# A change to a kernel

A Trainium2 kernel in Tile. Each change is traced through the code before it is run; then its result is given, and at the end why.

## The inputs

The reference program's inputs, by name, type and shape:

~~~text
L0_attn_x: float32 [16, 512, 128]
L0_attn_qkv_w: float32 [384, 128]
L0_attn_qkv_b: float32 [384]
L0_attn_proj_w: float32 [128, 128]
L0_attn_proj_b: float32 [128]
L0_ffn_router_w: float32 [160, 128]
L0_ffn_expert_bias: float32 [160]
L0_ffn_w_gate: float32 [160, 64, 128]
L0_ffn_w_down: float32 [160, 128, 64]
L0_ffn_w_gate_shared: float32 [64, 128]
L0_ffn_w_down_shared: float32 [128, 64]
L0_c: float32 [16, 128]
L0_wmod: float32 [128, 768]
~~~

## The kernel

This version passes the check below. Parts that the changes do not touch are left out, as marked.

~~~python
from contextlib import ExitStack
from itertools import chain
from types import SimpleNamespace
import concourse.bass as bass
import concourse.tile as tile
from concourse import mybir
from concourse._compat import with_exitstack
FP = mybir.dt.float32
BF = mybir.dt.bfloat16
I32 = mybir.dt.int32
AF = mybir.ActivationFunctionType
ALU = mybir.AluOpType
AX = mybir.AxisListType
PSUM = bass.MemoryType.PSUM
SA, CA, GA, SB, CB, GB = range(6)
NB = 16
S = 512
D = 128
P = 128
NBLK = S // P
H = 16
HD = 8
HP = 32
NG = H * HP // P
E = 160
I = 64
NC = E * I // P
NGR = 4
GB_ = NB // NGR
TB = GB_ * NBLK
TOPK = 8
NK = TOPK * TB + NC - 1
FAR = 1e30
TINY = 1e-30
EPS = 1e-5
TOPK_EPS = 1e-9
ROUTED = 2.5
SCALE = HD ** -0.5
OFF = [sum(S - P * a for a in range(i)) for i in range(NBLK + 1)]
@with_exitstack
def block_kernel(ctx: ExitStack, tc: tile.TileContext, t: dict, out: bass.AP):
    nc = tc.nc
    const = ctx.enter_context(tc.tile_pool(name="const", bufs=1))
    stats = ctx.enter_context(tc.tile_pool(name="stats", bufs=4))
    early = ExitStack()
    early_pool = early.enter_context(tc.tile_pool(name="early", bufs=1))
    def load(name, shape, dt=FP, rows=False, pool=const):
        dst = pool.tile(shape, dt, tag=name, name=name)
        nc.sync.dma_start(out=dst, in_=t[name].partition_broadcast(P) if rows else t[name])
        return dst
    x = const.tile([P, NB * NBLK, D], FP, tag="x", name="x")
    def load_x(eng, b):
        eng.dma_start(
            out=x[:, b * NBLK : (b + 1) * NBLK, :],
            in_=t["x"][b].rearrange("(n p) d -> p n d", p=P),
        )
    load_x(nc.gpsimd, 0)
    cT = load("cT", [D, NB])
    wmod = load("wmod", [D, 6 * D], pool=early_pool)
    c = SimpleNamespace(
        ident=load("ident", [P, P]),
        wqkv=load("wqkvT", [D, 3 * D], pool=early_pool),
        bqkv=load("bqkv", [P, 3 * D], rows=True, pool=early_pool),
        cos=load("cos", [P, NBLK, HD], pool=early_pool),
        sin=load("sin", [P, NBLK, HD], pool=early_pool),
        mask_q=load("mask_q", [P, P], pool=early_pool),
        mask_k=load("mask_k", [P, P], pool=early_pool),
    )
    for b in range(1, NB):
        load_x(nc.sync if b % 2 else nc.gpsimd, b)
    c.wproj = load("wprojT", [D, D], pool=early_pool)
    c.bproj = load("bproj", [D, 1])
    c.wrout = load("wroutT", [D, E])
    c.bias_e = load("bias_e", [P, E], rows=True)
    c.wgs = load("wgsT", [D, I])
    c.wds = load("wdsT", [I, D])
    c.bias_p = load("bias_p", [NC, 2])
    c.onesb = load("onesb", [P, P], BF)
    c.ones = load("ones", [P, 1])
    c.earlier = load("earlier", [P, P], BF)
    c.pairs = load("pairs", [NC, 2, NC])
    c.spread = load("spread", [NC, 2, E])
    c.blocks = load("blocks", [P, NK])
    c.slots = load("slots", [P, NK])
    c.wg = const.tile([D, NC, P + 2], FP, tag="wg", name="wg")
# ... lines 86 to 90 left out
    zeros = early_pool.tile([P, 1, D], FP, tag="zeros", name="zeros")
    nc.gpsimd.memset(zeros, 0.0)
    for rows in xg:
# ... lines 94 to 96 left out
    eps = const.tile([P, 1], FP, tag="eps", name="eps")
    nc.vector.memset(eps, EPS)
    mod = const.tile([D, 6, NB], FP, tag="mod", name="mod")
    with tc.tile_pool(name="pmod", bufs=1, space=PSUM) as pp, tc.tile_pool(
        name="smod", bufs=1
    ) as sp:
        sc = sp.tile([D, NB], FP)
        nc.scalar.activation(sc, cT, AF.Silu)
        pm = pp.tile([D, 6, NB], FP)
# ... lines 106 to 112 left out
        for k in (GA, GB):
            g = mod[:, k, :]
            sign = sp.tile([D, NB], FP)
            nc.vector.tensor_scalar(sign, g, 0.0, 2.0, ALU.is_ge, ALU.mult)
            nc.vector.tensor_scalar(sign, sign, 1.0, None, ALU.subtract)
            mag = sp.tile([D, NB], FP)
# ... lines 119 to 122 left out
    stat1 = const.tile([P, NB * NBLK, 2], FP, tag="stat1", name="stat1")
    stat2 = const.tile([P, NB * NBLK, 2], FP, tag="stat2", name="stat2")
    def moments(stat, n):
        six = stats.tile([P, 6], FP, tag="six", name="six")
        nc.vector.bn_stats(six, x[:, n, :])
        nc.vector.bn_aggr(stat[:, n, :], six)
    def invert(stat, sl):
        nc.scalar.activation(stat[:, sl, 1], stat[:, sl, 1], AF.Sqrt, bias=eps)
        nc.vector.reciprocal(stat[:, sl, 1], stat[:, sl, 1])
    def normalized(pool, stat, n):
        xn = pool.tile([P, D], FP, tag="xn", name="xn", bufs=4)
        nc.vector.tensor_scalar(
            xn, x[:, n, :], stat[:, n, 0:1], stat[:, n, 1:2], ALU.subtract, ALU.mult
        )
        return xn
    def first_statistics(blocks):
        for n in range(blocks.start, blocks.stop):
            moments(stat1, n)
        invert(stat1, blocks)
    first_statistics(slice(0, NBLK))
    attention(tc, c, x, mod, (stat1, stat2), (first_statistics, moments, normalized))
    early.close()
    invert(stat2, slice(0, NB * NBLK))
    experts(tc, c, t, x, mod, stat2, (xg, yg), out)
def drain(steps):
    for _ in steps:
        pass
def attention(tc, c, x, mod, statistics, normalization):
# ... lines 151 to 153 left out
    with ExitStack() as ctx:
        sb = ctx.enter_context(tc.tile_pool(name="attn", bufs=2))
        pads = ctx.enter_context(tc.tile_pool(name="pads", bufs=1))
        ps = ctx.enter_context(tc.tile_pool(name="attn_ps", bufs=1, space=PSUM))
        def bank2():
            return ps.tile([P, 2, S], FP, tag="s", name="s", bufs=3)
        kpad = pads.tile([P, NBLK, H, HP], FP, tag="kpad", name="kpad")
        qpads = [
            pads.tile([P, NBLK, H, HP], FP, tag=f"qpad{i}", name=f"qpad{i}") for i in range(2)
        ]
        vpads = [
            pads.tile([P, NBLK, H, HP], FP, tag=f"vpad{i}", name=f"vpad{i}") for i in range(2)
        ]
        for n, pad in enumerate((kpad, qpads[0], vpads[0], qpads[1], vpads[1])):
            (nc.gpsimd if n % 2 else nc.vector).memset(pad, 0.0)
        for pad in (kpad, *vpads):
            nc.gpsimd.memset(pad[:, :, :, HD : HD + 1], 1.0)
        def masked(sc, mask):
            nc.vector.tensor_tensor(sc, sc, mask.unsqueeze(1).broadcast_to([P, 2, P]), ALU.add)
        kTs, qTs = {}, {}
        def prepare(b):
            n0 = b * NBLK
            xns = [normalized(sb, stat1, n0 + j) for j in range(NBLK)]
            yield
            pt = bank2()
            for j in range(NBLK):
                nc.tensor.transpose(pt[:, 0, j * P : (j + 1) * P], xns[j], c.ident)
            hT = sb.tile([D, S], FP, tag="hT", name="hT")
            nc.vector.tensor_scalar(
                hT, pt[:, 0, :], mod[:, CA, b : b + 1], mod[:, SA, b : b + 1], ALU.mult, ALU.add
            )
            yield
            qpad, v = qpads[b % 2], vpads[b % 2]
            for half in range(2):
                js = slice(2 * half, 2 * half + 2)
                pq = bank2()
                for jj in range(2):
                    j = 2 * half + jj
                    nc.tensor.matmul(
                        pq[:, jj, 0 : 3 * D],
                        lhsT=hT[:, j * P : (j + 1) * P],
                        rhs=c.wqkv,
# ... lines 196 to 198 left out
                qk = sb.tile([P, 2, 2 * H, HD], FP, tag="qk", name="qk")
                nc.vector.tensor_tensor(
                    qk.rearrange("p j h d -> p j (h d)"),
                    pq[:, :, 0 : 2 * D],
                    c.bqkv[:, 0 : 2 * D].unsqueeze(1).broadcast_to([P, 2, 2 * D]),
                    ALU.add,
                )
                nc.vector.tensor_tensor(
                    v[:, js, :, 0:HD],
                    pq[:, :, 2 * D : 3 * D].rearrange("p j (h d) -> p j h d", d=HD),
                    c.bqkv[:, 2 * D : 3 * D]
                    .rearrange("p (h d) -> p h d", d=HD)
                    .unsqueeze(1)
                    .broadcast_to([P, 2, H, HD]),
                    ALU.add,
                )
                yield
                ra = sb.tile([P, 2, 2 * H, HD], FP, tag="ra", name="ra", bufs=1)
                rb = sb.tile([P, 2, 2 * H, HD], FP, tag="rb", name="rb", bufs=1)
                nc.gpsimd.tensor_tensor(
                    ra, qk, c.cos[:, js, :].unsqueeze(2).broadcast_to([P, 2, 2 * H, HD]), ALU.mult
                )
                lo, hi = slice(0, HD // 2), slice(HD // 2, HD)
                for to, of in ((lo, hi), (hi, lo)):
                    nc.vector.tensor_tensor(
                        rb[:, :, :, to],
                        qk[:, :, :, of],
                        c.sin[:, js, to].unsqueeze(2).broadcast_to([P, 2, 2 * H, HD // 2]),
                        ALU.mult,
                    )
                nc.vector.tensor_tensor(
                    qpad[:, js, :, 0:HD], ra[:, :, 0:H, :], rb[:, :, 0:H, :], ALU.add
                )
                nc.gpsimd.tensor_tensor(
                    kpad[:, js, :, 0:HD], ra[:, :, H:, :], rb[:, :, H:, :], ALU.add
                )
                yield
            for g in range(NG):
                kT = kTs[b, g] = sb.tile([P, S], FP, tag="kT", name="kT", bufs=6)
                qT = qTs[b, g] = sb.tile([P, S], FP, tag="qT", name="qT", bufs=5)
                pt = bank2()
                for side, pad in ((0, kpad), (1, qpad)):
                    for j in range(NBLK):
                        nc.tensor.transpose(
                            pt[:, side, j * P : (j + 1) * P],
                            pad[:, j, 4 * g : 4 * g + 4, :].rearrange("p h d -> p (h d)"),
                            c.ident,
                        )
                nc.scalar.copy(kT, pt[:, 0, :])
                nc.vector.tensor_copy(qT, pt[:, 1, :])
                yield
        def maxima(b, g):
            kT, qT, qpad = kTs[b, g], qTs[b, g], qpads[b % 2]
            for j in range(NBLK):
                n = P * (j + 1)
                for pr in range(2):
                    sc = bank2()
                    for a in range(2):
                        r = HP * (2 * pr + a)
                        nc.tensor.matmul(
                            sc[:, a, 0:n],
                            lhsT=qT[r : r + HD, j * P : (j + 1) * P],
                            rhs=kT[r : r + HD, 0:n],
                            start=True,
                            stop=True,
                        )
                    masked(sc[:, :, n - P : n], c.mask_q)
                    h = 4 * g + 2 * pr
                    nc.vector.tensor_reduce(
                        qpad[:, j, h : h + 2, HD], sc[:, :, 0:n], AX.X, ALU.max, negate=True
                    )
        def shifted(b, g):
            pt = bank2()
            for j in range(NBLK):
                nc.tensor.transpose(
                    pt[:, 0, j * P : (j + 1) * P],
                    qpads[b % 2][:, j, 4 * g : 4 * g + 4, :].rearrange("p h d -> p (h d)"),
                    c.ident,
                )
            qm = sb.tile([P, S], FP, tag="qm", name="qm")
            nc.scalar.copy(qm, pt[:, 0, :])
            return qm
        def exponentials(b, g, pr, qm):
            kT = kTs[b, g]
            pT = sb.tile([P, 2, OFF[NBLK]], FP, tag="pT", name="pT")
            for i in range(NBLK):
                n = S - P * i
                sc = bank2()
                for a in range(2):
                    r = HP * (2 * pr + a)
                    nc.tensor.matmul(
                        sc[:, a, 0:n],
                        lhsT=kT[r : r + HD + 1, i * P : (i + 1) * P],
                        rhs=qm[r : r + HD + 1, i * P : S],
                        start=True,
                        stop=True,
                    )
                masked(sc[:, :, 0:P], c.mask_k)
                nc.scalar.activation(
                    pT[:, :, OFF[i] : OFF[i] + n], sc[:, :, 0:n], AF.Exp, scale=SCALE
                )
            return pT
        def weighted(b, g, pr, pT, av):
            v = vpads[b % 2]
            for i in range(NBLK):
                for a in range(2):
                    r = 2 * pr + a
                    nc.tensor.matmul(
                        av[HP * r : HP * (r + 1), i * P : S],
                        lhsT=v[:, i, 4 * g + r, :],
                        rhs=pT[:, a, OFF[i] : OFF[i + 1]],
                        start=(i == 0),
                        stop=(i == NBLK - 1),
                    )
        def collect(g, av, att):
            avs = sb.tile([P, S], FP, tag="avs", name="avs")
            nc.scalar.copy(avs, av)
            yield
            pt = bank2()
            for j in range(NBLK):
                nc.tensor.transpose(
                    pt[:, 0, j * P : (j + 1) * P], avs[:, j * P : (j + 1) * P], c.ident
                )
            wide = pt[:, 0, :].rearrange("p (j h d) -> p j h d", j=NBLK, d=HP)
            rs = sb.tile([P, NBLK, P // HP], FP, tag="rs", name="rs")
            nc.vector.reciprocal(rs, wide[:, :, :, HD])
            n = HD * P // HP
            nc.vector.tensor_tensor(
                att[:, :, g * n : (g + 1) * n].rearrange("p j (h d) -> p j h d", d=HD),
                wide[:, :, :, 0:HD],
                rs.unsqueeze(3).broadcast_to([P, NBLK, P // HP, HD]),
                ALU.mult,
            )
            yield
        def project(b, att):
            n0 = b * NBLK
            pt = bank2()
            for j in range(NBLK):
                nc.tensor.transpose(pt[:, 0, j * P : (j + 1) * P], att[:, j, :], c.ident)
            aT = sb.tile([D, S], FP, tag="aT", name="aT")
            nc.scalar.copy(aT, pt[:, 0, :])
            yield
            py = bank2()
            nc.tensor.matmul(py[:, 0, :], lhsT=c.wproj, rhs=aT, start=True, stop=True)
            yT = sb.tile([D, S], FP, tag="yT", name="yT")
            nc.vector.tensor_scalar(
                yT, py[:, 0, :], c.bproj, mod[:, GA, b : b + 1], ALU.add, ALU.mult
            )
            yield
            pt = bank2()
            for j in range(NBLK):
                nc.tensor.transpose(
                    pt[:, 0, j * P : (j + 1) * P], yT[:, j * P : (j + 1) * P], c.ident
                )
            xb = x[:, n0 : n0 + NBLK, :]
            nc.vector.tensor_tensor(
                xb, xb, pt[:, 0, :].rearrange("p (j d) -> p j d", d=D), ALU.add
            )
            for j in range(NBLK):
                moments(stat2, n0 + j)
            yield
        drain(prepare(0))
        first_statistics(slice(NBLK, NB * NBLK))
        ending = iter(())
        for b in range(NB):
            coming = prepare(b + 1) if b + 1 < NB else iter(())
            att = sb.tile([P, NBLK, D], FP, tag="att", name="att")
            maxima(b, 0)
            for g in range(NG):
                qm = shifted(b, g)
                if g + 1 < NG:
                    maxima(b, g + 1)
                next(ending, None)
                av = ps.tile([P, S], FP, tag="av", name="av", bufs=2)
                last = None
                for pr in range(2):
                    pT = exponentials(b, g, pr, qm)
                    if last is not None:
                        weighted(b, g, *last, av)
                    last = (pr, pT)
                    next(ending, None)
                    next(coming, None)
                weighted(b, g, *last, av)
                next(coming, None)
                ended = collect(g, av, att)
                next(ended)
                ending = chain(ending, ended)
            drain(coming)
            ending = chain(ending, project(b, att))
        drain(ending)
def experts(tc, c, t, x, mod, stat2, slots, out):
    nc = tc.nc
    with ExitStack() as ctx:
        wp = ctx.enter_context(tc.tile_pool(name="moew", bufs=1))
        gp = ctx.enter_context(tc.tile_pool(name="group", bufs=2))
        sb = ctx.enter_context(tc.tile_pool(name="moe", bufs=2))
        ps = ctx.enter_context(tc.tile_pool(name="moe_ps", bufs=2, space=PSUM))
        def bank(shape=None, dt=FP):
            return ps.tile(shape or [P, S], dt, tag="m", name="m", bufs=4)
        wd = wp.tile([P, NC, D], FP, tag="wd", name="wd")
        for k in range(8):
            sl = slice(k * NC // 8, (k + 1) * NC // 8)
            nc.sync.dma_start(out=wd[:, sl, :], in_=t["wdT"][:, sl, :])
        class Group:
            def __init__(self, g):
                self.g = g
                self.h = gp.tile([P, TB, D], FP, tag="h", name="h")
                self.gate = gp.tile([P, GB_, D], FP, tag="gate", name="gate", bufs=3)
                self.scale = gp.tile([P, TB], FP, tag="scale", name="scale", bufs=3)
                self.idx = gp.tile([P, TB, 8], I32, tag="idx", name="idx", bufs=3)
                self.shift = gp.tile([P, NK, 2], FP, tag="shift", name="shift")
                self.pid = gp.tile([1, NK], I32, tag="pid", name="pid")
                self.m = gp.tile([P, TB, E], BF, tag="m", name="m", bufs=1)
                self.before = gp.tile([P, TB + 1, E], BF, tag="before", name="before", bufs=1)
                self.xg, self.yg = (pair[g % 2] for pair in slots)
        def route(gr, i):
# ... lines 415 to 427 left out
            row = sb.tile([P, 2, D], FP, tag="row", name="row")
# ... lines 429 to 446 left out
            hT = sb.tile([D, S], FP, tag="hT", name="hT", bufs=1)
            nc.scalar.copy(hT, pt)
            yield
            prob = sb.tile([P, NBLK, E], FP, tag="prob", name="prob", bufs=1)
# ... lines 451 to 469 left out
            top = sb.tile([P, NBLK, 8], FP, tag="top", name="top")
# ... lines 471 to 495 left out
            us = sb.tile([I, S], FP, tag="sh", name="us", bufs=1)
# ... lines 497 to 508 left out
            sh = sb.tile([P, NBLK, D], FP, tag="sh", name="sh", bufs=1)
# ... lines 510 to 518 left out
        def place(gr):
# ... lines 520 to 529 left out
            num = gp.tile([NC, 6], FP, tag="num", name="num", bufs=1)
            whole = gp.tile([NC, 1], I32, tag="whole", name="whole", bufs=1)
# ... lines 532 to 545 left out
            edge = gp.tile([NC, 2], FP, tag="edge", name="edge", bufs=1)
# ... lines 547 to 560 left out
            first = gp.tile([P, E], FP, tag="first", name="first", bufs=1)
            nc.vector.tensor_scalar(first, pb, 1.0, None, ALU.add)
            yield
            ended = gp.tile([NC, NK], FP, tag="ended", name="ended", bufs=1)
            nc.vector.tensor_scalar(ended, c.blocks[:NC, :], edge[:, 1:2], None, ALU.is_ge)
            of = gp.tile([NC, NK], FP, tag="of", name="of", bufs=1)
# ... lines 567 to 572 left out
            lim = gp.tile([P, 2, NK], FP, tag="lim", name="lim", bufs=1)
# ... lines 574 to 596 left out
            for u in range(TB // 2):
# ... lines 598 to 608 left out
                key = sb.tile([P, 2, E], FP, tag="key", name="key", bufs=1)
# ... lines 610 to 613 left out
                eight = sb.tile([P, 2, 8], FP, tag="eight", name="eight")
# ... lines 615 to 635 left out
        NQ = (NK + 3) // 4
        class Quad:
            def __init__(self, gr, q):
                self.gr, self.q = gr, q
                self.n = min(4, NK - 4 * q)
                self.w = self.n * P
                self.rows = slice(4 * q * P, (4 * q + self.n) * P)
            def load(self):
                self.xs = sb.tile([P, 4, D], FP, tag="xs", name="xs", bufs=3)
                nc.sync.dma_start(
                    out=self.xs[:, : self.n, :],
                    in_=self.gr.xg[self.rows, :].rearrange("(n p) d -> p n d", p=P),
                )
            def turn(self):
# ... lines 650 to 659 left out
                self.xT = sb.tile([P, S], FP, tag="xT", name="xT")
                nc.vector.tensor_copy(self.xT[:, : self.w], pt[:, : self.w])
            def up(self):
                n = self.n
                pu = ps.tile([P, 4, 256], FP, tag="u", name="u", bufs=2)
# ... lines 665 to 672 left out
                z = sb.tile([P, 4, 2], FP, tag="z", name="z", bufs=3)
                zi = sb.tile([P, 4, 2], FP, tag="zi", name="zi", bufs=3)
# ... lines 675 to 681 left out
                self.u = sb.tile([P, 4, P + 2], FP, tag="su", name="su")
# ... lines 683 to 689 left out
            def back(self):
                pt = bank()
                for j in range(self.n):
                    nc.tensor.transpose(pt[:, j * P : (j + 1) * P], self.u[:, j, 0:P], c.ident)
                self.hT = sb.tile([P, S], FP, tag="hwT", name="hwT")
                nc.scalar.copy(self.hT[:, : self.w], pt[:, : self.w])
            def down(self):
# ... lines 697 to 705 left out
                y = sb.tile([P, 4, D], FP, tag="y", name="y")
# ... lines 707 to 711 left out
        def combine(gr, i):
            b = gr.g * GB_ + i
            n0, t0 = b * NBLK, i * NBLK
            o = sb.tile([P, NBLK, D], FP, tag="o", name="o", bufs=1)
            for j in range(NBLK):
                got = sb.tile([P, 8, D], FP, tag="got", name="got")
# ... lines 718 to 727 left out
                s = sb.tile([P, D], FP, tag="s", name="s")
# ... lines 729 to 740 left out
        def compute(gr, beside):
            quads = [Quad(gr, q) for q in range(NQ)]
            for i in range(-2, NQ + 3):
                for stage, q in (("load", i + 2), ("turn", i), ("up", i - 1), ("back", i - 2), ("down", i - 3)):
                    if 0 <= q < NQ:
                        getattr(quads[q], stage)()
                next(beside, None)
            drain(beside)
        def arrive(gr):
            for i in range(GB_):
                yield from route(gr, i)
# ... lines 752 to 754 left out
        groups.append(Group(1))
        drain(arrive(groups[1]))
        beside = [place(groups[1])]
        for g in range(NGR):
            if g + 2 < NGR:
                groups.append(Group(g + 2))
                beside.append(arrive(groups[g + 2]))
            compute(groups[g], chain(*beside))
            beside = [chain(*(combine(groups[g], i) for i in range(GB_)))]
            if g + 2 < NGR:
                beside.append(place(groups[g + 2]))
        drain(chain(*beside))
_OUT = (NB, S, D)
def _constants():
    import ml_dtypes
    import numpy as np
    bf = ml_dtypes.bfloat16
    half = HD // 2
    freqs = np.float32(1.0) / np.float32(10000.0) ** (
        np.arange(half, dtype=np.float32) / np.float32(half)
    )
    angles = np.arange(S, dtype=np.float32)[:, None] * freqs[None, :].astype(np.float32)
    cos, sin = np.cos(angles), np.sin(angles)
    by_block = lambda a: np.ascontiguousarray(
        a.reshape(NBLK, P, HD).transpose(1, 0, 2).astype(np.float32)
    )
    above = np.triu(np.ones((P, P), np.float32), k=1) * np.float32(-1e30)
    pair, expert = np.arange(NC), np.arange(E)
    slot, block = np.arange(P), np.arange(NK)
    return {
        "cos": by_block(np.concatenate([cos, cos], -1)),
        "sin": by_block(np.concatenate([-sin, sin], -1)),
        "ident": np.eye(P, dtype=np.float32),
        "onesb": np.ones((P, P), bf),
        "ones": np.ones((P, 1), np.float32),
        "earlier": np.triu(np.ones((P, P)), k=1).astype(bf),
        "pairs": np.stack(
            [pair[:, None] < pair[None, :], pair[:, None] <= pair[None, :]], 1
        ).astype(np.float32),
        "spread": np.stack(
            [pair[:, None] == expert // 2, (pair[:, None] == expert // 2) & (expert % 2 == 1)], 1
        ).astype(np.float32),
        "blocks": np.tile(block.astype(np.float32), (P, 1)),
        "slots": (slot[:, None] + P * block[None, :]).astype(np.float32),
        "mask_q": above,
        "mask_k": above.T,
    }
def kernel(**inputs):
    import numpy as np
    import concourse.bacc as bacc
    from concourse.bass_utils import run_bass_kernel_spmd
    a = {k.removeprefix("L0_"): np.asarray(v) for k, v in inputs.items()}
    arrays = {
        "x": a["attn_x"],
        "cT": a["c"].T,
        "wmod": a["wmod"],
        "wqkvT": a["attn_qkv_w"].T,
        "bqkv": a["attn_qkv_b"],
        "wprojT": a["attn_proj_w"].T,
        "bproj": a["attn_proj_b"].reshape(D, 1),
        "wroutT": a["ffn_router_w"].T,
        "bias_e": a["ffn_expert_bias"],
        "wgsT": a["ffn_w_gate_shared"].T,
        "wdsT": a["ffn_w_down_shared"].T,
        "bias_p": a["ffn_expert_bias"].reshape(NC, 2),
        "wgT": np.concatenate(
            [
                a["ffn_w_gate"].transpose(2, 0, 1).reshape(D, NC, P),
                a["ffn_router_w"].T.reshape(D, NC, 2),
            ],
            -1,
        ),
        "wdT": a["ffn_w_down"].transpose(0, 2, 1).reshape(NC, P, D).transpose(1, 0, 2),
    }
    arrays |= _constants()
    nc = bacc.Bacc("TRN2", target_bir_lowering=False, num_devices=1)
    given, aps = {}, {}
    for name, v in arrays.items():
        v = np.ascontiguousarray(v)
        given[f"in_{name}"] = v
        aps[name] = nc.dram_tensor(
            f"in_{name}", v.shape, mybir.dt.from_np(v.dtype), kind="ExternalInput"
        ).ap()
    out = nc.dram_tensor("out", _OUT, FP, kind="ExternalOutput").ap()
    with tile.TileContext(nc) as tc:
        block_kernel(tc, aps, out)
    r = run_bass_kernel_spmd(nc, [given], core_ids=[0])
    return r.results[0]["out"]
~~~

## The check

Each version is built for the chip and then run in the instruction-level simulator with its race detector on. The run must end, and the outputs must be finite and agree with the reference within bounds. A version can fail by a data race, a semaphore race, a deadlock, NaN or inf, wrong values, a read of memory that it has not written, or a refusal by the build. The simulator fills memory that was never written with NaN and refuses most reads of bytes that still belong to an earlier tile. Tile gives a tile its slot at its first write; tiles of one tag take their slots in the order in which the code first writes them, while other ready work may be reordered; a deadlock over slots is found when the kernel is built.

## Change 1, to the kernel above

~~~diff
--- before.py
+++ after.py
@@ -21,7 +21,11 @@
 H = 16
 HD = 8
 HP = 32
-NG = H * HP // P
+GH = P // HP
+NG = H // GH
+NREP = 4
+MROW = 96
+VW = 168
 E = 160
 I = 64
 NC = E * I // P
@@ -59,12 +63,14 @@
     wmod = load("wmod", [D, 6 * D], pool=early_pool)
     c = SimpleNamespace(
         ident=load("ident", [P, P]),
-        wqkv=load("wqkvT", [D, 3 * D], pool=early_pool),
-        bqkv=load("bqkv", [P, 3 * D], rows=True, pool=early_pool),
-        cos=load("cos", [P, NBLK, HD], pool=early_pool),
-        sin=load("sin", [P, NBLK, HD], pool=early_pool),
-        mask_q=load("mask_q", [P, P], pool=early_pool),
-        mask_k=load("mask_k", [P, P], pool=early_pool),
+        wqk=load("wqk", [D, 2, 2, D], pool=early_pool),
+        bqk=load("bqk", [D, 2, 2], pool=early_pool),
+        wv=load("wvT", [D, D], pool=early_pool),
+        bv=load("bv", [P, D], rows=True, pool=early_pool),
+        turn=load("turn", [D, 2, S], pool=early_pool),
+        identb=load("identb", [P, P], BF, pool=early_pool),
+        mask_q=load("mask_q", [P, P], BF, pool=early_pool),
+        mask_k=load("mask_k", [P, P], BF, pool=early_pool),
     )
     for b in range(1, NB):
         load_x(nc.sync if b % 2 else nc.gpsimd, b)
@@ -147,6 +153,8 @@
 def drain(steps):
     for _ in steps:
         pass
+def heads_of(v):
+    return v[:, :, 0 : H * (HD + 1)].rearrange("p n (h e) -> p n h e", e=HD + 1)
 def attention(tc, c, x, mod, statistics, normalization):
     nc = tc.nc
     stat1, stat2 = statistics
@@ -157,169 +165,179 @@
         ps = ctx.enter_context(tc.tile_pool(name="attn_ps", bufs=1, space=PSUM))
         def bank2():
             return ps.tile([P, 2, S], FP, tag="s", name="s", bufs=3)
-        kpad = pads.tile([P, NBLK, H, HP], FP, tag="kpad", name="kpad")
-        qpads = [
-            pads.tile([P, NBLK, H, HP], FP, tag=f"qpad{i}", name=f"qpad{i}") for i in range(2)
-        ]
-        vpads = [
-            pads.tile([P, NBLK, H, HP], FP, tag=f"vpad{i}", name=f"vpad{i}") for i in range(2)
-        ]
-        for n, pad in enumerate((kpad, qpads[0], vpads[0], qpads[1], vpads[1])):
-            (nc.gpsimd if n % 2 else nc.vector).memset(pad, 0.0)
-        for pad in (kpad, *vpads):
-            nc.gpsimd.memset(pad[:, :, :, HD : HD + 1], 1.0)
-        def masked(sc, mask):
-            nc.vector.tensor_tensor(sc, sc, mask.unsqueeze(1).broadcast_to([P, 2, P]), ALU.add)
-        kTs, qTs = {}, {}
+        def bank(shape=None, dt=FP):
+            return ps.tile(shape or [P, S], dt, tag="o", name="o", bufs=1)
+        reps = []
+        for i in range(NREP):
+            pair = [
+                pads.tile([P, GH, S], BF, tag=f"{side}rep{i}", name=f"{side}rep{i}")
+                for side in "qk"
+            ]
+            for n, rep in enumerate(pair):
+                (nc.vector if (i + n) % 2 else nc.gpsimd).memset(rep, 0.0)
+            nc.gpsimd.memset(pair[1][MROW : MROW + 3], 1.0)
+            reps.append(pair)
+        vs = [pads.tile([P, NBLK, VW], FP, tag=f"v{i}", name=f"v{i}") for i in range(3)]
+        for v in vs:
+            nc.gpsimd.memset(v, 0.0)
+            nc.gpsimd.memset(heads_of(v)[:, :, :, HD : HD + 1], 1.0)
+        parts = [tc.dram_tile([2, 3, D, S], BF, name=f"parts{i}") for i in range(3)]
         def prepare(b):
             n0 = b * NBLK
             xns = [normalized(sb, stat1, n0 + j) for j in range(NBLK)]
             yield
-            pt = bank2()
-            for j in range(NBLK):
-                nc.tensor.transpose(pt[:, 0, j * P : (j + 1) * P], xns[j], c.ident)
+            pt = bank()
+            for j in range(NBLK):
+                nc.tensor.transpose(pt[:, j * P : (j + 1) * P], xns[j], c.ident)
             hT = sb.tile([D, S], FP, tag="hT", name="hT")
-            nc.vector.tensor_scalar(
-                hT, pt[:, 0, :], mod[:, CA, b : b + 1], mod[:, SA, b : b + 1], ALU.mult, ALU.add
+            nc.scalar.activation(
+                hT, pt, AF.Identity, bias=mod[:, SA, b : b + 1], scale=mod[:, CA, b : b + 1]
             )
             yield
-            qpad, v = qpads[b % 2], vpads[b % 2]
-            for half in range(2):
-                js = slice(2 * half, 2 * half + 2)
+            rot = []
+            for n in range(2):
                 pq = bank2()
-                for jj in range(2):
-                    j = 2 * half + jj
+                for side in range(2):
                     nc.tensor.matmul(
-                        pq[:, jj, 0 : 3 * D],
-                        lhsT=hT[:, j * P : (j + 1) * P],
-                        rhs=c.wqkv,
+                        pq[:, side, :],
+                        lhsT=c.wqk[:, n, side, :],
+                        rhs=hT,
                         start=True,
                         stop=True,
                     )
-                qk = sb.tile([P, 2, 2 * H, HD], FP, tag="qk", name="qk")
-                nc.vector.tensor_tensor(
-                    qk.rearrange("p j h d -> p j (h d)"),
-                    pq[:, :, 0 : 2 * D],
-                    c.bqkv[:, 0 : 2 * D].unsqueeze(1).broadcast_to([P, 2, 2 * D]),
-                    ALU.add,
-                )
-                nc.vector.tensor_tensor(
-                    v[:, js, :, 0:HD],
-                    pq[:, :, 2 * D : 3 * D].rearrange("p j (h d) -> p j h d", d=HD),
-                    c.bqkv[:, 2 * D : 3 * D]
-                    .rearrange("p (h d) -> p h d", d=HD)
-                    .unsqueeze(1)
-                    .broadcast_to([P, 2, H, HD]),
-                    ALU.add,
-                )
-                yield
-                ra = sb.tile([P, 2, 2 * H, HD], FP, tag="ra", name="ra", bufs=1)
-                rb = sb.tile([P, 2, 2 * H, HD], FP, tag="rb", name="rb", bufs=1)
-                nc.gpsimd.tensor_tensor(
-                    ra, qk, c.cos[:, js, :].unsqueeze(2).broadcast_to([P, 2, 2 * H, HD]), ALU.mult
-                )
-                lo, hi = slice(0, HD // 2), slice(HD // 2, HD)
-                for to, of in ((lo, hi), (hi, lo)):
-                    nc.vector.tensor_tensor(
-                        rb[:, :, :, to],
-                        qk[:, :, :, of],
-                        c.sin[:, js, to].unsqueeze(2).broadcast_to([P, 2, 2 * H, HD // 2]),
+                r = sb.tile([P, 2, S], FP, tag="rot", name="rot")
+                for side in range(2):
+                    nc.vector.scalar_tensor_tensor(
+                        r[:, side, :],
+                        pq[:, side, :],
+                        c.bqk[:, n, side : side + 1],
+                        c.turn[:, n, :],
+                        ALU.add,
                         ALU.mult,
                     )
-                nc.vector.tensor_tensor(
-                    qpad[:, js, :, 0:HD], ra[:, :, 0:H, :], rb[:, :, 0:H, :], ALU.add
-                )
-                nc.gpsimd.tensor_tensor(
-                    kpad[:, js, :, 0:HD], ra[:, :, H:, :], rb[:, :, H:, :], ALU.add
-                )
+                rot.append(r)
                 yield
-            for g in range(NG):
-                kT = kTs[b, g] = sb.tile([P, S], FP, tag="kT", name="kT", bufs=6)
-                qT = qTs[b, g] = sb.tile([P, S], FP, tag="qT", name="qT", bufs=5)
-                pt = bank2()
-                for side, pad in ((0, kpad), (1, qpad)):
-                    for j in range(NBLK):
-                        nc.tensor.transpose(
-                            pt[:, side, j * P : (j + 1) * P],
-                            pad[:, j, 4 * g : 4 * g + 4, :].rearrange("p h d -> p (h d)"),
-                            c.ident,
-                        )
-                nc.scalar.copy(kT, pt[:, 0, :])
-                nc.vector.tensor_copy(qT, pt[:, 1, :])
-                yield
-        def maxima(b, g):
-            kT, qT, qpad = kTs[b, g], qTs[b, g], qpads[b % 2]
-            for j in range(NBLK):
-                n = P * (j + 1)
-                for pr in range(2):
-                    sc = bank2()
-                    for a in range(2):
-                        r = HP * (2 * pr + a)
-                        nc.tensor.matmul(
-                            sc[:, a, 0:n],
-                            lhsT=qT[r : r + HD, j * P : (j + 1) * P],
-                            rhs=kT[r : r + HD, 0:n],
-                            start=True,
-                            stop=True,
-                        )
-                    masked(sc[:, :, n - P : n], c.mask_q)
-                    h = 4 * g + 2 * pr
-                    nc.vector.tensor_reduce(
-                        qpad[:, j, h : h + 2, HD], sc[:, :, 0:n], AX.X, ALU.max, negate=True
-                    )
-        def shifted(b, g):
-            pt = bank2()
+            pv = bank([P, NBLK, D])
+            for j in range(NBLK):
+                nc.tensor.matmul(
+                    pv[:, j, :], lhsT=hT[:, j * P : (j + 1) * P], rhs=c.wv, start=True, stop=True
+                )
+            nc.vector.tensor_tensor(
+                heads_of(vs[b % 3])[:, :, :, 0:HD],
+                pv.rearrange("p j (h d) -> p j h d", d=HD),
+                c.bv.rearrange("p (h d) -> p h d", d=HD)
+                .unsqueeze(1)
+                .broadcast_to([P, NBLK, H, HD]),
+                ALU.add,
+            )
+            yield
+            r, t = rot
+            nc.gpsimd.tensor_tensor(r, r, t, ALU.add)
+            yield
+            three = sb.tile([P, 2, 3, S], BF, tag="three", name="three")
+            nc.scalar.copy(three[:, :, 0, :], r)
+            nc.vector.tensor_tensor(r, r, three[:, :, 0, :], ALU.subtract)
+            yield
+            nc.scalar.copy(three[:, :, 1, :], r)
+            nc.vector.tensor_tensor(three[:, :, 2, :], r, three[:, :, 1, :], ALU.subtract)
+            nc.sync.dma_start(
+                out=parts[b % 3].rearrange("s i p t -> p s i t"), in_=three
+            )
+            yield
+        def fetch(gg):
+            b, g = divmod(gg, NG)
+            gs = slice(GH * HD * g, GH * HD * (g + 1))
+            of = parts[b % 3][:, :, gs, :].rearrange("s i (d h) t -> s i d (h t)", h=GH)
+            q, k = (rep.rearrange("r h t -> r (h t)") for rep in reps[gg % NREP])
+            for i in range(3):
+                r = slice(3 * HD * i, 3 * HD * (i + 1))
+                nc.sync.dma_start(
+                    out=q[r], in_=of[0, i].unsqueeze(0).broadcast_to([3, HD, GH * S])
+                )
+                nc.sync.dma_start(out=k[r], in_=of[1])
+        mins = {}
+        def maxima(gg, j, pr):
+            q, k = reps[gg % NREP]
+            n = P * (j + 1)
+            sc = bank2()
+            for a in range(2):
+                h = 2 * pr + a
+                nc.tensor.matmul(
+                    sc[:, a, 0:n],
+                    lhsT=q[0:MROW, h, j * P : (j + 1) * P],
+                    rhs=k[0:MROW, h, 0:n],
+                    start=True,
+                    stop=False,
+                )
+                nc.tensor.matmul(
+                    sc[:, a, n - P : n], lhsT=c.identb, rhs=c.mask_q, start=False, stop=True
+                )
+            if gg not in mins:
+                mins[gg] = sb.tile([P, NBLK, GH], FP, tag="mins", name="mins", bufs=3)
+            nc.vector.tensor_reduce(
+                mins[gg][:, j, 2 * pr : 2 * pr + 2], sc[:, :, 0:n], AX.X, ALU.max, negate=True
+            )
+        def shift(gg):
+            m = mins.pop(gg)
+            ms = sb.tile([P, NBLK, 3, GH], BF, tag="ms", name="ms")
+            nc.vector.tensor_copy(ms[:, :, 0, :], m)
+            nc.vector.tensor_tensor(m, m, ms[:, :, 0, :], ALU.subtract)
+            nc.vector.tensor_copy(ms[:, :, 1, :], m)
+            nc.vector.tensor_tensor(ms[:, :, 2, :], m, ms[:, :, 1, :], ALU.subtract)
+            yield
+            pm = bank([3 * GH, S], BF)
             for j in range(NBLK):
                 nc.tensor.transpose(
-                    pt[:, 0, j * P : (j + 1) * P],
-                    qpads[b % 2][:, j, 4 * g : 4 * g + 4, :].rearrange("p h d -> p (h d)"),
-                    c.ident,
-                )
-            qm = sb.tile([P, S], FP, tag="qm", name="qm")
-            nc.scalar.copy(qm, pt[:, 0, :])
-            return qm
-        def exponentials(b, g, pr, qm):
-            kT = kTs[b, g]
-            pT = sb.tile([P, 2, OFF[NBLK]], FP, tag="pT", name="pT")
-            for i in range(NBLK):
-                n = S - P * i
-                sc = bank2()
-                for a in range(2):
-                    r = HP * (2 * pr + a)
-                    nc.tensor.matmul(
-                        sc[:, a, 0:n],
-                        lhsT=kT[r : r + HD + 1, i * P : (i + 1) * P],
-                        rhs=qm[r : r + HD + 1, i * P : S],
-                        start=True,
-                        stop=True,
-                    )
-                masked(sc[:, :, 0:P], c.mask_k)
-                nc.scalar.activation(
-                    pT[:, :, OFF[i] : OFF[i] + n], sc[:, :, 0:n], AF.Exp, scale=SCALE
-                )
-            return pT
-        def weighted(b, g, pr, pT, av):
-            v = vpads[b % 2]
-            for i in range(NBLK):
-                for a in range(2):
-                    r = 2 * pr + a
-                    nc.tensor.matmul(
-                        av[HP * r : HP * (r + 1), i * P : S],
-                        lhsT=v[:, i, 4 * g + r, :],
-                        rhs=pT[:, a, OFF[i] : OFF[i + 1]],
-                        start=(i == 0),
-                        stop=(i == NBLK - 1),
-                    )
+                    pm[:, j * P : (j + 1) * P], ms[:, j].rearrange("p i h -> p (i h)"), c.identb
+                )
+            mT = sb.tile([3 * GH, S], BF, tag="mT", name="mT")
+            nc.scalar.copy(mT, pm)
+            q = reps[gg % NREP][0]
+            for i in range(3):
+                nc.sync.dma_start(
+                    out=q[MROW + i : MROW + i + 1], in_=mT[GH * i : GH * (i + 1), :]
+                )
+            yield
+        def exponentials(gg, i, pr, pT):
+            q, k = reps[gg % NREP]
+            n = S - P * i
+            sc = bank2()
+            for a in range(2):
+                h = 2 * pr + a
+                nc.tensor.matmul(
+                    sc[:, a, 0:n],
+                    lhsT=k[:, h, i * P : (i + 1) * P],
+                    rhs=q[:, h, i * P : S],
+                    start=True,
+                    stop=False,
+                )
+                nc.tensor.matmul(
+                    sc[:, a, 0:P], lhsT=c.identb, rhs=c.mask_k, start=False, stop=True
+                )
+            nc.scalar.activation(
+                pT[:, 2 * pr : 2 * pr + 2, 0:n], sc[:, :, 0:n], AF.Exp, scale=SCALE
+            )
+        def weighted(gg, i, pT, av):
+            b, g = divmod(gg, NG)
+            for r in range(GH):
+                at = (GH * g + r) * (HD + 1)
+                nc.tensor.matmul(
+                    av[HP * r : HP * (r + 1), i * P : S],
+                    lhsT=vs[b % 3][:, i, at : at + HP],
+                    rhs=pT[:, r, 0 : S - P * i],
+                    start=(i == 0),
+                    stop=(i == NBLK - 1),
+                )
         def collect(g, av, att):
             avs = sb.tile([P, S], FP, tag="avs", name="avs")
             nc.scalar.copy(avs, av)
             yield
-            pt = bank2()
+            pt = bank()
             for j in range(NBLK):
                 nc.tensor.transpose(
-                    pt[:, 0, j * P : (j + 1) * P], avs[:, j * P : (j + 1) * P], c.ident
-                )
-            wide = pt[:, 0, :].rearrange("p (j h d) -> p j h d", j=NBLK, d=HP)
+                    pt[:, j * P : (j + 1) * P], avs[:, j * P : (j + 1) * P], c.ident
+                )
+            wide = pt.rearrange("p (j h d) -> p j h d", j=NBLK, d=HP)
             rs = sb.tile([P, NBLK, P // HP], FP, tag="rs", name="rs")
             nc.vector.reciprocal(rs, wide[:, :, :, HD])
             n = HD * P // HP
@@ -332,59 +350,71 @@
             yield
         def project(b, att):
             n0 = b * NBLK
-            pt = bank2()
-            for j in range(NBLK):
-                nc.tensor.transpose(pt[:, 0, j * P : (j + 1) * P], att[:, j, :], c.ident)
-            aT = sb.tile([D, S], FP, tag="aT", name="aT")
-            nc.scalar.copy(aT, pt[:, 0, :])
-            yield
-            py = bank2()
-            nc.tensor.matmul(py[:, 0, :], lhsT=c.wproj, rhs=aT, start=True, stop=True)
-            yT = sb.tile([D, S], FP, tag="yT", name="yT")
+            pt = bank()
+            for j in range(NBLK):
+                nc.tensor.transpose(pt[:, j * P : (j + 1) * P], att[:, j, :], c.ident)
+            aT = sb.tile([D, S], FP, tag="aT", name="aT", bufs=1)
+            nc.scalar.copy(aT, pt)
+            yield
+            py = bank()
+            nc.tensor.matmul(py, lhsT=c.wproj, rhs=aT, start=True, stop=True)
+            yT = sb.tile([D, S], FP, tag="yT", name="yT", bufs=1)
             nc.vector.tensor_scalar(
-                yT, py[:, 0, :], c.bproj, mod[:, GA, b : b + 1], ALU.add, ALU.mult
+                yT, py, c.bproj, mod[:, GA, b : b + 1], ALU.add, ALU.mult
             )
             yield
-            pt = bank2()
+            pt = bank()
             for j in range(NBLK):
                 nc.tensor.transpose(
-                    pt[:, 0, j * P : (j + 1) * P], yT[:, j * P : (j + 1) * P], c.ident
+                    pt[:, j * P : (j + 1) * P], yT[:, j * P : (j + 1) * P], c.ident
                 )
             xb = x[:, n0 : n0 + NBLK, :]
-            nc.vector.tensor_tensor(
-                xb, xb, pt[:, 0, :].rearrange("p (j d) -> p j d", d=D), ALU.add
-            )
+            nc.vector.tensor_tensor(xb, xb, pt.rearrange("p (j d) -> p j d", d=D), ALU.add)
+            yield
             for j in range(NBLK):
                 moments(stat2, n0 + j)
             yield
+        NGG = NB * NG
         drain(prepare(0))
+        fetch(0)
+        fetch(1)
         first_statistics(slice(NBLK, NB * NBLK))
+        drain(prepare(1))
+        for gg in range(2):
+            for j in reversed(range(NBLK)):
+                for pr in range(2):
+                    maxima(gg, j, pr)
+            drain(shift(gg))
+        fetch(2)
         ending = iter(())
-        for b in range(NB):
-            coming = prepare(b + 1) if b + 1 < NB else iter(())
-            att = sb.tile([P, NBLK, D], FP, tag="att", name="att")
-            maxima(b, 0)
-            for g in range(NG):
-                qm = shifted(b, g)
-                if g + 1 < NG:
-                    maxima(b, g + 1)
+        coming = iter(())
+        for gg in range(NGG):
+            b, g = divmod(gg, NG)
+            if g == 0:
+                drain(coming)
+                coming = prepare(b + 2) if b + 2 < NB else iter(())
+                att = sb.tile([P, NBLK, D], FP, tag="att", name="att")
+            if gg + 3 < NGG:
+                fetch(gg + 3)
+            av = ps.tile([P, S], FP, tag="av", name="av", bufs=1)
+            last = None
+            for i in range(NBLK):
+                pT = sb.tile([P, GH, S], FP, tag="pT", name="pT", bufs=3)
+                for pr in range(2):
+                    exponentials(gg, i, pr, pT)
+                    if gg + 2 < NGG:
+                        maxima(gg + 2, NBLK - 1 - i, pr)
+                if last is not None:
+                    weighted(gg, *last, av)
+                last = (i, pT)
                 next(ending, None)
-                av = ps.tile([P, S], FP, tag="av", name="av", bufs=2)
-                last = None
-                for pr in range(2):
-                    pT = exponentials(b, g, pr, qm)
-                    if last is not None:
-                        weighted(b, g, *last, av)
-                    last = (pr, pT)
-                    next(ending, None)
-                    next(coming, None)
-                weighted(b, g, *last, av)
                 next(coming, None)
-                ended = collect(g, av, att)
-                next(ended)
-                ending = chain(ending, ended)
-            drain(coming)
-            ending = chain(ending, project(b, att))
+            weighted(gg, *last, av)
+            ended = collect(g, av, att)
+            next(ended)
+            ending = chain(ending, shift(gg + 2) if gg + 2 < NGG else iter(()), ended)
+            if g == NG - 1:
+                ending = chain(ending, project(b, att))
         drain(ending)
 def experts(tc, c, t, x, mod, stat2, slots, out):
     nc = tc.nc
@@ -765,6 +795,9 @@
                 beside.append(place(groups[g + 2]))
         drain(chain(*beside))
 _OUT = (NB, S, D)
+def _dims():
+    import numpy as np
+    return np.tile(np.repeat(np.arange(HD), GH), NG)
 def _constants():
     import ml_dtypes
     import numpy as np
@@ -774,16 +807,19 @@
         np.arange(half, dtype=np.float32) / np.float32(half)
     )
     angles = np.arange(S, dtype=np.float32)[:, None] * freqs[None, :].astype(np.float32)
-    cos, sin = np.cos(angles), np.sin(angles)
-    by_block = lambda a: np.ascontiguousarray(
-        a.reshape(NBLK, P, HD).transpose(1, 0, 2).astype(np.float32)
+    cos, sin = np.cos(angles).T, np.sin(angles).T
+    turn = np.stack(
+        [
+            np.concatenate([cos, cos])[_dims()],
+            np.concatenate([-sin, sin])[_dims()],
+        ],
+        1,
     )
     above = np.triu(np.ones((P, P), np.float32), k=1) * np.float32(-1e30)
     pair, expert = np.arange(NC), np.arange(E)
     slot, block = np.arange(P), np.arange(NK)
     return {
-        "cos": by_block(np.concatenate([cos, cos], -1)),
-        "sin": by_block(np.concatenate([-sin, sin], -1)),
+        "turn": turn.astype(np.float32),
         "ident": np.eye(P, dtype=np.float32),
         "onesb": np.ones((P, P), bf),
         "ones": np.ones((P, 1), np.float32),
@@ -796,20 +832,27 @@
         ).astype(np.float32),
         "blocks": np.tile(block.astype(np.float32), (P, 1)),
         "slots": (slot[:, None] + P * block[None, :]).astype(np.float32),
-        "mask_q": above,
-        "mask_k": above.T,
+        "identb": np.eye(P, dtype=np.float32).astype(bf),
+        "mask_q": above.astype(bf),
+        "mask_k": above.T.astype(bf),
     }
 def kernel(**inputs):
     import numpy as np
     import concourse.bacc as bacc
     from concourse.bass_utils import run_bass_kernel_spmd
     a = {k.removeprefix("L0_"): np.asarray(v) for k, v in inputs.items()}
+    order = np.arange(D).reshape(NG, GH, HD).transpose(0, 2, 1).reshape(D)
+    both = np.stack([order, order ^ (HD // 2)])
+    wqk = a["attn_qkv_w"][: 2 * D].reshape(2, D, D)[:, both]
+    bqk = a["attn_qkv_b"][: 2 * D].reshape(2, D)[:, both]
     arrays = {
         "x": a["attn_x"],
         "cT": a["c"].T,
         "wmod": a["wmod"],
-        "wqkvT": a["attn_qkv_w"].T,
-        "bqkv": a["attn_qkv_b"],
+        "wqk": wqk.transpose(3, 1, 0, 2),
+        "bqk": bqk.transpose(2, 1, 0),
+        "wvT": a["attn_qkv_w"][2 * D :].T,
+        "bv": a["attn_qkv_b"][2 * D :],
         "wprojT": a["attn_proj_w"].T,
         "bproj": a["attn_proj_b"].reshape(D, 1),
         "wroutT": a["ffn_router_w"].T,
~~~

### Trace

1. Hunks in order.
- Constants: `GH=4`, `NG=4`, `NREP=4`, `MROW=96`, `VW=168`.
- Early loads: `wqk`, `bqk`, `wv`, `bv`, `turn`, `identb` and bf16 masks replace `wqkv`, `bqkv`, `cos`, `sin` and the fp32 masks.
- `heads_of` views a v buffer as 16 heads of 9 columns.
- Pools: a one-bank tag `o` with `bufs=1`; four q/k pairs `reps`; three `vs`; three DRAM `parts`.
- `prepare` builds rotated q and k transposed, splits them into three bf16 parts and stores them. `fetch` reloads them.
- `maxima`, `shift`, `exponentials`, `weighted` are rewritten per global group `gg`; `collect` and `project` use `bank()`, and `project` gains a yield.
- The main loop becomes `for gg in range(NGG)`, with `fetch(gg + 3)`, `maxima(gg + 2, ...)` and a chain `ending` that carries `shift(gg + 2)`.
- Host: `_dims`, `turn`, `order`, `both`.

2. PSUM space. Tag `s` is [P, 2, 512] fp32, 4 KiB, three buffers: 6 banks. `o` takes 1 and `av` takes 1. The total is 8 of 8, so it fits.

3. Can the single `o` slot deadlock? Each `bank()` tile is written and fully read before the next yield: `pt` into `hT`, `pv` into `vs`, `pm` into `mT`, `pt` into `rs` and `att`, `pt` into `aT`, `py` into `yT`, `pt` into `xb`. No holder waits for a second `o` tile, so no cycle forms.

4. SBUF. Pads were 5 × 8192 = 40960 bytes; now 8 × 4096 + 3 × 2688 = 40832. In the attention pool `kT`, `qT` (22 KiB) and `qm` leave; `three` (12 KiB) and `rot` (8 KiB) enter; `pT` goes from 20 to 24 KiB. Growth is small, so no sum is needed.

5. Host layouts. `wqk` is (side, n, out, in) transposed (3,1,0,2), giving (in, n, side, out), which matches [D, 2, 2, D]. `order` places g·32 + h·8 + d at g·32 + d·4 + h, and `_dims` gives d there. `order ^ 4` swaps the halves, and `[-sin, sin]` gives the sign of the old rotation. These agree.

6. `fetch` rows. For i=0, q rows 0..23 get q part 0 three times, while k rows 0..23 get k parts 0, 1, 2; i=2 ends at row 71. All nine products occur once. Rows 72..95 are zero by memset. The views differ in rank (24 rows against 3 × 8), but the counts match (24 × 2048). `parts` row stride in `(d h) t` is 4·S per d, and (h t) is contiguous. k rows 96..98 are 1.0, and rows 99..127 are zero on both sides, so the 128-row matmul in `exponentials` reads defined bytes.

7. Accumulation. Each `sc[:, a, :]` is one bank; the first matmul has `start=True`, and the mask matmul adds to columns already written. The Trainium skill (PSUM) says a matmul without `first_mm` adds where the bit is set, so the mask is added. `weighted` starts at i=0 over all 512 columns, each head in its own quadrant. The last head reads v columns 135..166, inside 168.

8. `pm` is a bf16 transpose of [P, 12] into [12, 128] pieces: even count, unit step, legal by the same page. The `mT` row is 4i + h, and the DMA puts part i, head h into `q[96 + i, h]`. Correct once it has happened.

9. Buffer reuse. `fetch(gg+3)` overwrites `reps[(gg-1)%4]`, last used by group gg-1, already issued. `prepare(b+2)` writes `parts` and `vs` of index (b-1)%3, whose last readers were issued in batch b-1. `prepare` has 8 yields against 16 calls, plus the drain. These hold.

10. When does `shift(gg+2)` run? Is its DMA into q rows 96..98 always written in the code before `exponentials(gg+2, 0, ...)` reads them? Tile derives order from the order of the code, so a read written earlier gets the older bytes. `next(ending, None)` runs four times per group, each time after that i's exponentials. Yields: `shift` 2, the remaining part of `collect` 1, `project` 4 (after `aT`, `yT`, `xb`, the moments). `chain` steps over an exhausted generator without costing a call.

11. First trips.
- gg=0: `ending` is empty; afterwards [s2A, s2B, c0].
- gg=1: all three run. Afterwards [s3A, s3B, c1].
- gg=2: all run; s2B came before group 2. Afterwards [s4A, s4B, c2].
- gg=3: all run. Afterwards [s5A, s5B, c3, p1, p2, p3, p4].

12. Middle trips.
- gg=4: s5A, s5B, c3, p1 run. Left p2, p3, p4; append s6A, s6B, c4.
- gg=5: p2, p3, p4, s6A run. Left s6B, c4; append s7A, s7B, c5.
- gg=6: at i=0, `exponentials(6, 0, 0, pT)` and pr=1 are written first. Only then does the first `next(ending)` run s6B, which holds `out=q[MROW + i : MROW + i + 1]`.

So the read of `reps[2][0][96:99]` for key block 0 sees what `shift(2)` left from batch 0. `fetch(6)` does not touch rows 96..98.

13. Does anything else force s6B earlier? `drain(coming)` drains only `prepare`; `ending` is drained only after the loop. Nothing does. With three yields in `project`, gg=5 would have run p2, p3, s6A, s6B; the yield after the `xb` add is what pushes s6B over.

14. Does it recur? gg=6 runs s6B, c4, s7A, s7B; gg=7 runs c5, s8A, s8B, c6, leaving nothing. gg=7 then appends seven as gg=3 did, so the pattern repeats: group g=2 of every batch from 1 to 15 (last gg=62) takes the shift of four groups earlier for i=0.

15. Effect. For i=0 the exponent is scale·(score − old max), for i=1..3 scale·(score − new max). Query block 0 uses only key block 0, so its normalization cancels the error. Queries 128..511 mix blocks with inconsistent factors exp(scale·(new max − old max)), in four heads of fifteen batches. The values stay finite, since the stale rows are real maxima of similar size. The result also reaches the router, where small changes can alter the top-8 choice.

16. Race or deadlock from this? The late DMA is an ordinary write after a read, and Tile orders it; `mins` (3 buffers) and `ms` (2) free in time, because s6A runs before `mins[8]` is written. `avs` of group 4 is released in gg=6 before group 6 writes its own. None arises.

17. Weighing. The stale shift follows from counting yields and occurs on every schedule. Other places close. The remaining doubt is whether the scores are so small that the mismatch stays within bounds. The forecast is finite but wrong values.

Verdict before the run: it gives wrong values (chance of passing: 14 in 100).

### Result

The version produced NaN or inf.

~~~text
NonfiniteError: rs_1941 has 56 nonfinite elements, 0.341796875%
~~~

## Trying a fix

Step 12 found the fault. The 56 nonfinite elements of `rs_1941` (of about 16384 by the percentage) fit its stale maxima: large score differences can empty query block 0's sum before `reciprocal`. Step 15 wrongly kept them finite. `shift(gg + 2)` must precede the backlog, whatever its length.

~~~diff
--- before.py
+++ after.py
@@ -413,5 +413,5 @@
             ended = collect(g, av, att)
             next(ended)
-            ending = chain(ending, shift(gg + 2) if gg + 2 < NGG else iter(()), ended)
+            ending = chain(shift(gg + 2) if gg + 2 < NGG else iter(()), ending, ended)
             if g == NG - 1:
                 ending = chain(ending, project(b, att))
~~~

Both parts of `shift(gg + 2)` now run in the first two trips of group gg + 1, so the DMA into rows 96 to 98 is always written before group gg + 2 reads them. `collect` and `project` keep their order. Group 4's `avs` is read in the last trip of group 6, before group 6 writes its own, so two buffers suffice. No space total changes. The remaining risk is a numerical fault that the nonfinite values hid. Chance of passing: 85 in 100.

The patched version passed the check.

The run confirms that the earlier `shift` restores finite, agreeing values; no chip run was made. The patch cures the fault and gives up only placement: `collect` and `project` pieces wait longer, most of them up to two trips, and the `moments` piece of `project` four (from the third trip of group 5 to the third trip of group 6, for example). One reading needs qualifying. The message's percentage does give 16384 elements; `rs` in `collect`, the only tile of that name in the printed code, has 2048, and its view `rs.unsqueeze(3).broadcast_to([P, NBLK, P // HP, HD])` has 16384. An infinite sum alone would have reciprocal 0; an empty sum gives inf directly. Dropping a `project` yield would also restore the order, but only by count.

## Why change 1 failed

A consumer sees only the writes that stand before it in the code; Tile keeps that order, so a producer queued behind other work needs a bound on that work. The stale read is in the program itself, no race, and a chip would execute it too. The earlier kernel called `qm = shifted(b, g)` in each group before that group's `exponentials`, outside any queue.

The trace in hindsight. Steps 10 to 14 reached the cause and their counts hold. Step 15 went wrong: "The values stay finite, since the stale rows are real maxima of similar size", and "its normalization cancels the error". Similar size was assumed. The stale row belongs to another batch, whose `hT` is scaled by its own `mod[:, CA, b : b + 1]`, and to other queries, so nothing printed bounds old maximum minus score. Cancellation needs a finite, nonzero fp32 denominator. The true row maximum guarantees one term equal to about 1; the stale one removes that guarantee, and a first query with a single key has only one term to lose. Following `AF.Exp` into `reciprocal` would have put inf beside finite wrong values in the forecast. Which of the two appears depends on inputs not printed, but the softmax guard was visibly gone. Step 17 inherited the error. Step 4's "Growth is small" is also wrong, without effect on the verdict: the items it lists for the attention pool remove 26 KiB (`qm` is 4 KiB) and add 24. The patched version passed with nothing but the shift's place in the queue changed, so no second fault showed.

To carry over. When deferred generator steps share one queue, count the calls against the pieces queued before each consumer; and where a softmax may use a stale maximum, follow the exponential to the reciprocal before calling the result finite.
